# A change to a kernel

A Trainium2 kernel in Tile. Each change is traced through the code before it is run; then its result is given, and at the end why.

## The inputs

From the reference program:

~~~python
kernel_name = 'mk_macaron_d1_jaxref_r8_ac37a9'
_drawn_inputs = setup_inputs
def setup_inputs(seed: int=0):
    np.random.seed(seed)
    _w = jnp.asarray
    def _L0_attn_setup():
        import jax, jax.numpy as jnp
        import numpy as np
        D_MODEL = 128
        NUM_HEADS = 16
        D_K = D_MODEL // NUM_HEADS
        BATCH, SEQ = (2, 256)
        key = jax.random.key(seed)
        k = jax.random.split(key, 5)
        std = np.sqrt(2.0 / (D_MODEL + D_MODEL)).astype(np.float32)
        return {'x': jax.random.normal(k[0], (BATCH, SEQ, D_MODEL), dtype=jnp.float32), 'WQ': jax.random.normal(k[1], (D_MODEL, D_MODEL), dtype=jnp.float32) * std, 'WK': jax.random.normal(k[2], (D_MODEL, D_MODEL), dtype=jnp.float32) * std, 'WV': jax.random.normal(k[3], (D_MODEL, D_MODEL), dtype=jnp.float32) * std, 'WO': jax.random.normal(k[4], (D_MODEL, D_MODEL), dtype=jnp.float32) * std}
    _L0_attn_in = _L0_attn_setup()
    def _L0_ffn_setup():
        import jax, jax.numpy as jnp
        import numpy as np
        B, T, D, H, E, TOPK = (2, 256, 128, 256, 8, 2)
        key = jax.random.key(seed)
        ks = jax.random.split(key, 5)
        s_in = 1.0 / np.sqrt(D)
        s_hid = 1.0 / np.sqrt(H)
        return {'x': jax.random.normal(ks[0], (B, T, D), dtype=jnp.float32), 'gate_w': jax.random.normal(ks[1], (E, D), dtype=jnp.float32) * s_in, 'w1': jax.random.normal(ks[2], (E, H, D), dtype=jnp.float32) * s_in, 'w2': jax.random.normal(ks[3], (E, D, H), dtype=jnp.float32) * s_hid, 'w3': jax.random.normal(ks[4], (E, H, D), dtype=jnp.float32) * s_in}
    _L0_ffn_in = _L0_ffn_setup()
    _d = {'L0_attn_x': _L0_attn_in['x'], 'L0_attn_WQ': _L0_attn_in['WQ'], 'L0_attn_WK': _L0_attn_in['WK'], 'L0_attn_WV': _L0_attn_in['WV'], 'L0_attn_WO': _L0_attn_in['WO'], 'L0_ffn_gate_w': _L0_ffn_in['gate_w'], 'L0_ffn_w1': _L0_ffn_in['w1'], 'L0_ffn_w2': _L0_ffn_in['w2'], 'L0_ffn_w3': _L0_ffn_in['w3']}
    _x0 = _d['L0_attn_x']
    _d['L0_attn_x'] = jax.random.normal(jax.random.fold_in(jax.random.key(seed), 1), (16, 256, 128), dtype=_x0.dtype)
    del _x0
    return _d
def setup_inputs(seed=0):
    import zlib
    import numpy as np
    out = dict(_drawn_inputs(seed))
    spreads = {}
    factors = {}
    for name, (base, spread) in spreads.items():
        noise = np.random.default_rng([zlib.crc32(name.encode()), seed]).standard_normal(out[name].shape)
        drawn = base * np.exp(spread * noise) if base else spread * noise
        out[name] = jnp.asarray(drawn.astype(out[name].dtype))
    for name, factor in factors.items():
        out[name] = (out[name] * factor).astype(out[name].dtype)
    return out
~~~

## The kernel

This version passes the check below. Parts that the changes do not touch are left out, as marked.

~~~python
import itertools
from contextlib import ExitStack
from types import SimpleNamespace
import concourse.bass as bass
import concourse.tile as tile
from concourse import mybir
from concourse.bass import ts
from concourse.masks import make_identity
from concourse._compat import with_exitstack
FP = mybir.dt.float32
BF = mybir.dt.bfloat16
I32 = mybir.dt.int32
AF = mybir.ActivationFunctionType
ALU = mybir.AluOpType
AX = mybir.AxisListType
PSUM = bass.MemoryType.PSUM
P = 128
NB, SEQ, D = 16, 256, 128
NH, DK = 16, 8
NE, NHID = 8, 256
NHC = NHID // P
NG = NH // 4
SET = (0, 0, 0, 1)
FROM = ((0,) * 4, (DK,) * 4, (2 * DK,) * 4, (0, 0, DK, DK))
TOP = (24, 25, 26, 27)
BLK = 512
NBLK = NB * SEQ // BLK
TPB = BLK // P
NT = NB * SEQ // P
EPS = 1e-5
HT = NT // 2
JG = 3
NJG = 13
class InTurn:
    def __init__(self, *pools):
        self.pools = itertools.cycle(pools)
    def tile(self, *args, **kwargs):
        return next(self.pools).tile(*args, **kwargs)
class Part:
    def __init__(self, first, blocks, scratch):
        self.first, self.blocks = first, blocks
        self.ht = blocks * TPB
        self.nj = 2 * self.ht + NE - 1
        self.ng = -(-self.nj // JG)
        self.x, self.y = scratch
MASKED = -1e30
@with_exitstack
def macaron_kernel(
    ctx: ExitStack,
    tc: tile.TileContext,
    x: bass.AP,
    wq: bass.AP,
    wk: bass.AP,
    wv: bass.AP,
    wo: bass.AP,
    gate_w: bass.AP,
    w1: bass.AP,
    w3: bass.AP,
    w2: bass.AP,
    out: bass.AP,
):
    nc = tc.nc
    const = ctx.enter_context(tc.tile_pool(name="const", bufs=1))
    xpool = ctx.enter_context(tc.tile_pool(name="xpool", bufs=1))
    tpool = ctx.enter_context(tc.tile_pool(name="tpool", bufs=2))
    work = ctx.enter_context(tc.tile_pool(name="work", bufs=2))
    small = ctx.enter_context(tc.tile_pool(name="small", bufs=6))
    beginning = ExitStack()
    beginning.enter_context(
        tc.manual_schedule(
            engines={
                mybir.EngineType.PE,
                mybir.EngineType.Pool,
                mybir.EngineType.DVE,
                mybir.EngineType.Activation,
            }
        )
    )
    xs = []
    for t in range(NBLK):
        xs.append(xpool.tile([P, TPB, D], FP, tag=f"x{t}", name=f"x{t}"))
    def load_x(*blocks):
        for t in blocks:
            nc.sync.dma_start(
                out=xs[t], in_=x[ts(t, BLK), :].rearrange("(c p) d -> p c d", p=P)
            )
    def scratch(name, blocks):
        rows = Part(0, blocks, (None, None)).nj * P
        return tuple(tc.dram_tile([rows, D], FP, name=f"{name}_{s}") for s in "xy")
    places = [scratch(f"rows{i}", n) for i, n in enumerate((1, 3, 4))]
    ZW = 16
    zeros = const.tile([P, ZW * D], FP)
    nc.vector.memset(zeros, 0.0)
    def clear(i, queue=nc.sync):
        rows = places[i][0].rearrange("(p c) d -> p (c d)", p=P)
        n = rows.shape[1]
        for at in range(0, n, ZW * D):
            w = min(ZW * D, n - at)
            queue.dma_start(out=rows[:, at : at + w], in_=zeros[:, 0:w])
    gw_sb = const.tile([D, NE], FP)
    nc.scalar.dma_start(out=gw_sb, in_=gate_w)
    load_x(0, 1)
    clear(0)
    load_x(2, 3)
    w13_sb = const.tile([D, NE, 2, NHID], FP)
    w2_sb = const.tile([P, NHC, NE, D], FP)
    w13_f = w13_sb.rearrange("d e w h -> d (e w h)")
    w2_f = w2_sb.rearrange("p c e d -> p (c e d)")
    for n, w in enumerate((w1, w3)):
        nc.sync.dma_start(out=w13_sb[:, :, n, :], in_=w.rearrange("d (e h) -> d e h", h=NHID))
    nc.sync.dma_start(out=w2_sb, in_=w2)
    clear(1)
    load_x(4, 5, 6, 7)
    wq_in = const.tile([D, NG, 4, 32], FP)
    wk_in = const.tile([D, NG, 4, 32], FP)
    wv_sb = const.tile([D, D], FP)
    wo_sb = const.tile([D, D], FP)
    nc.sync.dma_start(out=wq_in.rearrange("d g i c -> d (g i c)"), in_=wq)
    nc.sync.dma_start(out=wk_in.rearrange("d g i c -> d (g i c)"), in_=wk)
    nc.sync.dma_start(out=wv_sb, in_=wv)
    nc.sync.dma_start(out=wo_sb, in_=wo)
    ident = const.tile([P, P], FP)
    make_identity(nc, ident)
    neg_half = const.tile([P, TPB], FP)
    nc.gpsimd.memset(neg_half, -0.5)
    rank = const.tile([P, HT, NE], FP)
    for e in range(NE):
        nc.gpsimd.memset(rank[:, :, e], float(NE - e))
    ones_b = const.tile([P, P], BF)
    nc.vector.memset(ones_b, 1.0)
    before_f = const.tile([P, P], FP)
    nc.gpsimd.memset(before_f, 1.0)
    nc.gpsimd.affine_select(
        out=before_f,
        in_=before_f,
        compare_op=ALU.is_gt,
        fill=0.0,
        base=0,
# ... lines 139 to 141 left out
    before_b = const.tile([P, P], BF)
    nc.vector.tensor_scalar(before_b, before_f, -1.0, None, ALU.add)
    zero8 = const.tile([P, NE], FP)
    nc.vector.memset(zero8, 0.0)
    goes_on = {}
    for blocks in (1, 3, 4):
        n = blocks * TPB
        go = const.tile([P, NE, n], FP, tag=f"goes_on{n}", name=f"goes_on{n}")
        nc.gpsimd.memset(go.rearrange("p e t -> p (e t)"), 1.0)
        nc.gpsimd.memset(go[:, :, 0], 0.0)
        goes_on[n] = go.rearrange("p e t -> p (e t)")
    jgrid_i = const.tile([1, NJG * 4, NE], I32)
    nc.gpsimd.iota(
        jgrid_i, pattern=[[JG, NJG], [1, 4], [0, NE]], base=0, channel_multiplier=0
    )
    jgrid = const.tile([1, NJG * 4, NE], FP)
    nc.vector.tensor_copy(jgrid, jgrid_i)
    logits = const.tile([P, NT, NE], FP)
    placed, mpads, tops, vaugs = [], [], [], []
    def cleared(shape, tag):
        t = const.tile(shape, FP, tag=tag, name=tag)
        names = " ".join("abcd"[: len(shape) - 1])
        nc.scalar.copy(t.rearrange(f"p {names} -> p ({names})"), zeros[:, 0:1024])
        return t
    def value_columns(i):
        vaugs.append(cleared([P, 2, NH, 32], f"vaug{i}"))
    def value_ones(i):
        va = vaugs[i]
        va6 = va.rearrange("p k (j m i) c -> p (k j) m i c", j=2, m=2)
        for m in range(2):
            nc.gpsimd.memset(va6[:, :, m, :, 16 * m + DK], 1.0)
    for i in range(2):
        mpads.append(cleared([P, 2, NG, 4, 32], f"mpad{i}")[:, :, 0 : NG // 2])
        tops.append(const.tile([P, NG, 4, 3], FP, tag=f"top{i}", name=f"top{i}"))
    for i in range(2):
        value_columns(i)
    def moments(t):
        return finished(moments_in_steps(t))
    def finished(steps):
        while True:
            try:
                next(steps)
            except StopIteration as e:
                return e.value
    def moments_in_steps(t):
        xt = xs[t]
        st = small.tile([P, TPB, 6], FP, tag="bnst", name="st")
        mv = small.tile([P, TPB, 2], FP, tag="bnmv", name="mv")
# ... lines 190 to 194 left out
        ve = small.tile([P, TPB], FP, tag="ve", name="ve")
        nc.vector.tensor_scalar(ve, mv[:, :, 1], EPS, None, ALU.add)
        rstd = small.tile([P, TPB], FP, tag="rstd", name="rstd")
        nc.gpsimd.tensor_tensor(rstd, ve, neg_half, ALU.pow)
        return mv, rstd
    def normed_in_steps(t, mv, rstd):
        less = small.tile([P, TPB], FP, tag="less", name="less")
        nc.vector.scalar_tensor_tensor(less, mv[:, :, 0], -1.0, rstd, ALU.mult, ALU.mult)
        yield
        xn = xpool.tile([P, TPB, D], FP, tag=f"xn{t}", name=f"xn{t}")
# ... lines 205 to 215 left out
    def normed_by_scalar(t, mv, rstd, shared=False):
        less = small.tile([P, TPB], FP, tag="less", name="less")
        nc.vector.scalar_tensor_tensor(less, mv[:, :, 0], -1.0, rstd, ALU.mult, ALU.mult)
        xn = xpool.tile([P, TPB, D], FP, tag=f"xn{t}", name=f"xn{t}")
        for c in range(TPB):
            if shared and c >= TPB // 2:
                nc.vector.tensor_scalar(
# ... lines 223 to 226 left out
                    ALU.subtract,
                    ALU.mult,
                )
                continue
# ... lines 231 to 238 left out
    def norm_in_steps(t):
        mv, rstd = yield from moments_in_steps(t)
        yield
        return (yield from normed_in_steps(t, mv, rstd))
    def transposed(t, xn, ps, cuts=1):
        pt = ps.tile([P, BLK], FP, tag="misc", name="pt")
        for c in range(TPB):
            nc.tensor.transpose(pt[:, ts(c, P)], xn[:, c, :], ident)
        xnT = tpool.tile([D, BLK], FP, tag=f"xnT{t % 2}", name=f"xnT{t}")
        for h in range(cuts):
            w = BLK // cuts
            nc.scalar.copy(xnT[:, ts(h, w)], pt[:, ts(h, w)])
        return xnT
    untaken = {}
    def gate_logits(t, xnT, ps, late=False):
        pl = ps.tile([P, TPB, NE], FP, tag="misc", name="pl")
        for c in range(TPB):
            nc.tensor.matmul(
                out=pl[:, c, :], lhsT=xnT[:, ts(c, P)], rhs=gw_sb, start=True, stop=True
            )
        untaken[t] = pl
        if not late:
            take_logits(t)
    def take_logits(t):
        nc.vector.tensor_copy(logits[:, ts(t, TPB), :], untaken.pop(t))
    def route(part, ps):
        return finished(route_in_steps(part, ps))
    def route_in_steps(part, ps, fine=False, placed_at=None):
        ht = part.ht
        full = [P, ht, NE]
        lg = logits[:, part.first * TPB : part.first * TPB + ht, :]
        def new(name, shape=full, dt=FP, bufs=2):
            if ht in shape:
                at = shape.index(ht)
                big = work.tile(
                    shape[:at] + [HT] + shape[at + 1 :], dt, tag=f"g_{name}", name=name, bufs=bufs
                )
                return big[tuple([slice(None)] * at + [slice(0, ht)])]
            return work.tile(shape, dt, tag=f"g_{name}", name=name, bufs=bufs)
        def over(v):
            return v.unsqueeze(2).to_broadcast(full)
        def first_max(v, n):
            m = new(f"m{n}", [P, ht])
            nc.vector.tensor_reduce(m, v, AX.X, ALU.max)
            r = new(f"r{n}")
            nc.vector.tensor_tensor(r, v, over(m), ALU.is_equal)
            if fine:
                yield
            nc.vector.tensor_tensor(r, r, rank[:, 0:ht, :], ALU.mult)
            rm = new(f"rm{n}", [P, ht])
            nc.vector.tensor_reduce(rm, r, AX.X, ALU.max)
            hot = new(f"hot{n}")
# ... lines 291 to 293 left out
        yield
        rest = new("rest")
        nc.vector.scalar_tensor_tensor(rest, hot1, -3.0e38, lg, ALU.mult, ALU.add)
        m2, hot2 = yield from first_max(rest, 2)
        yield
        bf = work.tile([P, NE * HT], BF, tag="g_both", name="both")[:, 0 : NE * ht]
        both = bf.rearrange("p (e t) -> p t e", e=NE)
        nc.vector.tensor_tensor(both, hot1, hot2, ALU.add)
        d = new("d", [P, ht])
        nc.vector.tensor_tensor(d, m2, m1, ALU.subtract)
        yield
        pp = (ps or pools["side"]).tile([P, 2, NE * ht], FP, tag="misc", name="pc")
        for n, w in enumerate((ones_b, before_b)):
            nc.tensor.matmul(out=pp[:, n, :], lhsT=w, rhs=bf, start=True, stop=True)
        sums = work.tile([P, NE * HT], FP, tag="g_sums", name="sums")[:, 0 : NE * ht]
        nc.vector.tensor_tensor_scan(sums, goes_on[ht], pp[:, 0, :], 0.0, ALU.mult, ALU.add)
        ahead = work.tile([P, NE * HT], FP, tag="g_ahead", name="ahead")[:, 0 : NE * ht]
        nc.vector.tensor_tensor(ahead, sums, pp[:, 1, :], ALU.add)
        yield
        count = sums[:, ht - 1 :: ht]
        ci = new("ci", [P, NE], I32)
        nc.vector.tensor_scalar(ci, count, float(P - 1), None, ALU.add)
        nc.vector.tensor_scalar(ci, ci, 7, None, ALU.arith_shift_right)
        nt = new("nt", [P, NE])
        nc.vector.tensor_copy(nt, ci)
        upto = new("upto", [P, NE])
        nc.vector.tensor_tensor_scan(upto, nt, zero8, 0.0, ALU.add, ALU.add)
        base = new("base", [P, NE])
        nc.vector.tensor_tensor(base, upto, nt, ALU.subtract)
        yield
        ex = new("ex", [P, ht])
        nc.scalar.activation(ex, d, AF.Exp)
        row = new("row")
        nc.vector.scalar_tensor_tensor(
            row,
            base.unsqueeze(1).to_broadcast(full),
            float(P),
            ahead.rearrange("p (e t) -> p t e", e=NE),
            ALU.mult,
            ALU.add,
        )
        rows = new("rows", [P, 2, ht])
        pick = new("pick")
        for n, hot in enumerate((hot1, hot2)):
            if fine and n:
                yield
            nc.vector.tensor_tensor(pick, hot, row, ALU.mult)
            nc.vector.tensor_reduce(rows[:, n, :], pick, AX.X, ALU.add)
        rowi = new("rowi", [P, 2, ht], I32, bufs=3)
        nc.vector.tensor_copy(rowi, rows)
        if placed_at is not None:
            placed_at(rowi)
        yield
        grid = [1, part.ng * 4, NE]
        past = work.tile([1, NJG * 4, NE], FP, tag="g_past", name="past")[:, 0 : part.ng * 4, :]
        nc.vector.tensor_tensor(
            past,
            jgrid[:, 0 : part.ng * 4, :],
            upto[0:1, :].unsqueeze(1).to_broadcast(grid),
            ALU.is_ge,
        )
        if fine:
            yield
        ej = work.tile([1, NJG * 4], FP, tag="g_ej", name="ej")[:, 0 : part.ng * 4]
        nc.vector.tensor_reduce(ej, past, AX.X, ALU.add)
        eji = work.tile([1, NJG * 4], I32, tag="g_eji", name="eji", bufs=3)
        nc.vector.tensor_scalar(eji[:, 0 : part.ng * 4], ej, float(NE - 1), None, ALU.min)
        den = new("den", [P, ht])
        nc.vector.tensor_scalar(den, ex, 2.0, 2.0, ALU.mult, ALU.add)
        c = new("c", [P, 2, ht], bufs=3)
        nc.vector.reciprocal(c[:, 0, :], den)
        nc.vector.tensor_tensor(c[:, 1, :], ex, c[:, 0, :], ALU.mult)
        return rowi, eji, c
    def scatter(part, xns, rowi):
        key = f"scatter{groups[0]}"
        groups[0] += 1
        for t in range(part.ht):
            for n in range(2):
                i = nc.gpsimd.indirect_dma_start(
                    out=part.x,
                    out_offset=bass.IndirectOffsetOnAxis(ap=rowi[:, n, t : t + 1], axis=0),
                    in_=xns[part.first + t // TPB][:, t % TPB, :],
                    in_offset=None,
                )
                apart(i, key)
                yield
    groups = [0]
    def apart(i, key):
        tc.declare_no_dep(i.ins, group=key, reason="rows of their own")
        tc.add_to_no_dep_group(key, i.ins)
    def experts(part, eji):
        loaded, xTs, gs, es, ws = {}, {}, {}, {}, {}
        ys = {}
        def tiles(g):
            return min(JG, part.nj - g * JG)
        def load(g):
            xg = work.tile([P, JG, D], FP, tag="xg", name="xg", bufs=3)
            n = tiles(g)
            nc.sync.dma_start(
                out=xg[:, 0:n, :],
                in_=part.x[g * JG * P : (g * JG + n) * P, :].rearrange("(c p) d -> p c d", p=P),
            )
            loaded[g] = xg
        def turn(g):
            _, es[g] = nc.values_load_multi_w_load_instructions(
                eji[0:1, 4 * g : 4 * g + tiles(g)],
                engines=[mybir.EngineType.PE, mybir.EngineType.DVE],
                min_val=0,
                max_val=NE - 1,
                skip_runtime_bounds_check_because="the values are held within the experts",
            )
            px = made.banks.x.tile([P, JG, P], FP, tag="x", name="px")
            xg = loaded.pop(g)
            for c in range(tiles(g)):
                nc.tensor.transpose(px[:, c, :], xg[:, c, :], ident)
            xT = work.tile([D, JG, P], FP, tag="xgT", name="xgT", bufs=2)
            nc.scalar.copy(xT[:, 0 : tiles(g), :], px[:, 0 : tiles(g), :])
            xTs[g] = xT
        def weigh(j):
            g, c = divmod(j, JG)
            wt = work.tile([D, 2 * NHC, P], FP, tag="wt", name="wt", bufs=3)
            nc.vector.tensor_copy(
                wt.rearrange("d k h -> d (k h)"),
                w13_f[:, bass.ds(es[g][c] * (2 * NHID), 2 * NHID)],
            )
            ws[j] = wt
        def hidden(j):
            g, c = divmod(j, JG)
            ph = made.banks.h.tile([P, 2, NHC, P], FP, tag="h", name="ph")
            wt = ws.pop(j)
            for k in range(2 * NHC):
                nc.tensor.matmul(
                    out=ph[:, k // NHC, k % NHC, :],
                    lhsT=wt[:, k, :],
                    rhs=xTs[g][:, c, :],
                    start=True,
                    stop=True,
                )
            gt = work.tile([P, NHC, P], FP, tag="gt", name="gt", bufs=4)
            if made.by_tanh:
                nc.scalar.activation(gt, ph[:, 0], AF.Tanh, scale=0.5)
            else:
                nc.scalar.activation(gt, ph[:, 0], AF.Silu)
            gs[j] = gt
            return ph
        def gated(j, ph):
            gt = gs[j]
            if made.by_tanh:
                nc.vector.scalar_tensor_tensor(gt, gt, 1.0, ph[:, 0], ALU.add, ALU.mult)
                nc.vector.scalar_tensor_tensor(gt, gt, 0.5, ph[:, 1], ALU.mult, ALU.mult)
            else:
                nc.vector.tensor_tensor(gt, gt, ph[:, 1], ALU.mult)
        def project(j):
            g, c = divmod(j, JG)
            if c == 0:
                ys[g] = made.banks.y.tile([P, JG, D], FP, tag="y", name="py")
            gt = gs.pop(j)
            for hc in range(NHC):
                nc.tensor.matmul(
                    out=ys[g][:, c, :],
                    lhsT=gt[:, hc, :],
                    rhs=w2_f[:, bass.ds(es[g][c] * D + hc * (NE * D), D)],
                    start=(hc == 0),
                    stop=(hc == NHC - 1),
                )
            if c == tiles(g) - 1:
                n = c + 1
                yg = work.tile([P, JG, D], FP, tag="yg", name="yg", bufs=3)
                nc.scalar.copy(yg[:, 0:n, :], ys.pop(g)[:, 0:n, :])
                nc.scalar.dma_start(
                    out=part.y[g * JG * P : (g * JG + n) * P, :].rearrange(
                        "(c p) d -> p c d", p=P
                    ),
                    in_=yg[:, 0:n, :],
                )
        def fetch():
            load(0)
            load(1)
        def begin(banks):
            made.banks = banks
            turn(0)
            weigh(0)
            weigh(1)
            made.begun = True
        def run():
            for j in range(part.nj + 2):
                made.at = j
                ph = hidden(j) if j < part.nj else None
                if j < part.nj and j % JG == 0:
                    g = j // JG
                    if g + 2 < part.ng:
                        load(g + 2)
                    if g + 1 < part.ng:
                        turn(g + 1)
                if j + 2 < part.nj:
                    weigh(j + 2)
                if ph is not None:
                    gated(j, ph)
                if 0 <= j - 2:
                    project(j - 2)
                yield
        made = SimpleNamespace(part=part, fetch=fetch, begin=begin, tiles=run(), begun=False, by_tanh=False)
        return made
    def combine(part, rowi, c, after_block):
        late = []
        def add():
            t, n, yt = late.pop(0)
            b, k = divmod(t, TPB)
            xt = xs[part.first + b]
            nc.vector.scalar_tensor_tensor(
                xt[:, k, :], yt, c[:, n, t : t + 1], xt[:, k, :], ALU.mult, ALU.add
            )
            if k == TPB - 1 and n == 1:
                after_block(part.first + b)
        for t in range(part.ht):
            for n in range(2):
                yt = work.tile([P, D], FP, tag="yt", name="yt", bufs=8)
                nc.gpsimd.indirect_dma_start(
                    out=yt,
                    out_offset=None,
                    in_=part.y,
                    in_offset=bass.IndirectOffsetOnAxis(ap=rowi[:, n, t : t + 1], axis=0),
                )
                late.append((t, n, yt))
                if len(late) > 4:
                    add()
                yield
        while late:
            add()
    tick = const.tile([P, 1], FP)
    def every_other(transfers):
        for _ in transfers:
            yield
            yield
    def psum(stack, name, bufs, side=None):
        return stack.enter_context(tc.tile_pool(name=name, bufs=bufs, space=PSUM, side=side))
    def expert_banks(stack, one, hidden, side=None):
        return SimpleNamespace(
            x=psum(stack, "ps_x", one, side),
            h=psum(stack, "ps_h", hidden, side),
            y=psum(stack, "ps_y", one, side),
        )
    def manual():
        return tc.manual_schedule(
            engines={
                mybir.EngineType.PE,
                mybir.EngineType.Pool,
                mybir.EngineType.DVE,
                mybir.EngineType.Activation,
            }
        )
    pools = {}
    def experts_of(
# ... lines 547 to 553 left out
        opened=None,
        ahead=True,
    ):
        following = None
        def transfer():
            nc.gpsimd.memset(tick, 0.0)
            return next(beside, done)
        done = object()
        with opened or ExitStack() as stack:
            one = 1 if side[1] else 2
            if opened is None:
                banks = expert_banks(stack, one, 3 if side[1] else 4)
            else:
                banks = work.banks
                more = psum(stack, "ps_h2", 2)
                banks.h = InTurn(banks.h, more)
            if side[0]:
                pools["first"], pools["banks"] = psum(stack, "ps_f", 1), side[0]
            if side[1]:
                pools["side"] = psum(stack, "ps_m", side[1])
            stack.enter_context(manual())
            if not work.begun:
                work.fetch()
                work.begin(banks)
            work.banks = banks
            for _ in work.tiles:
                j = work.at
                for _ in range(pulls(j)):
                    next(aside, None)
                for _ in range(rate(j) if j >= 2 else 0):
                    transfer()
                if j == work.part.nj:
                    for _ in aside:
                        pass
                    while ahead and transfer() is not done:
                        pass
                    if then is not None:
                        following = then()
                        following.fetch()
                        following.begin(banks)
            while transfer() is not done:
                pass
        return following
    def attention(after):
        NP = NH // 2
        normed, ahead, xns, routes = {}, {}, {}, []
        qps, kps, qms = {}, {}, {}
        moves = []
        routing = [False]
        def ready(t):
            ahead[t] = yield from norm_in_steps(t)
            yield
        def project(b):
            if b % 2 == 0:
                normed[b // 2] = transposed(b // 2, ahead[b // 2], pools["side"])
                yield
            xT = normed[b // 2][:, ts(b % 2, SEQ)]
            qp = qps[b] = work.tile([P, NG, SEQ], FP, tag="qp", name="qp", bufs=3)
            kp = kps[b] = work.tile([P, 2, SEQ], FP, tag="kp", name="kp", bufs=3)
            def columns(i, pp):
                nc.tensor.matmul(out=pp, lhsT=placed[i], rhs=xT, start=True, stop=True)
            def both():
                pp = pools["side"].tile([P, SEQ], FP, tag="misc", name="ppb")
                columns(2, pp)
                nc.scalar.activation(qp[:, NG - 1, :], pp, AF.Copy, scale=q_own[:, NG - 1 : NG])
                for to, of in ((0, P // 2), (P // 2, 0)):
                    to, of = slice(to, to + P // 2), slice(of, of + P // 2)
                    nc.scalar.activation(
                        kp[to, 1, :], pp[of, :], AF.Identity, bias=k_bias[to, 1:2]
                    )
            pp = pools["side"].tile([P, SEQ], FP, tag="misc", name="ppq")
            columns(0, pp)
            for j in range(NG - 1):
                nc.scalar.activation(qp[:, j, :], pp, AF.Copy, scale=q_own[:, j : j + 1])
            yield
            pp = pools["side"].tile([P, SEQ], FP, tag="misc", name="ppk")
            columns(1, pp)
            nc.scalar.activation(kp[:, 0, :], pp, AF.Identity, bias=k_bias[:, 0:1])
            yield
            both()
            yield
            va = vaugs[b % 3]
            pv = pools["side"].tile([P, 2, D], FP, tag="misc", name="pv")
            for kt in range(2):
                nc.tensor.matmul(
                    out=pv[:, kt, :], lhsT=xT[:, ts(kt, P)], rhs=wv_sb, start=True, stop=True
                )
            va6 = va.rearrange("p k (j m i) c -> p (k j) m i c", j=2, m=2)
            pv6 = pv.rearrange("p k (j m i c) -> p (k j) m i c", j=2, m=2, i=4)
            for m in range(2):
                nc.scalar.copy(va6[:, :, m, :, 16 * m : 16 * m + DK], pv6[:, :, m, :, :])
            yield
        def first_scores(b, p, s):
            j, i0 = p // 2, 2 * (p % 2)
            qp, kp = qps[b], kps[b]
            for to, q, k in ((slice(0, 256), 1, slice(0, 256)), (slice(256, 384), 0, slice(0, 128))):
                for u in range(2):
                    r = slice(32 * (i0 + u), 32 * (i0 + u) + 32)
                    nc.tensor.matmul(
                        out=s[u][:, to],
                        lhsT=qp[r, j, ts(q, P)],
                        rhs=kp[r, SET[j], k],
                        start=(q == 1),
                        stop=False,
                    )
                yield
        def second_scores(b, p, s):
            j, i0 = p // 2, 2 * (p % 2)
            qm, kp = qms[b], kps[b]
            for to, k, q in ((slice(0, 128), 1, slice(128, 256)), (slice(128, 384), 0, slice(0, 256))):
                for u in range(2):
                    r = slice(32 * (i0 + u), 32 * (i0 + u) + 32)
                    nc.tensor.matmul(
                        out=s[:, u, to],
                        lhsT=kp[r, SET[j], ts(k, P)],
                        rhs=qm[r, j, q],
                        start=True,
                        stop=True,
                    )
                yield
        def maxima(b, p, s):
            j, i0 = p // 2, 2 * (p % 2)
            for u in range(2):
                nc.tensor.matmul(
                    out=s[u][:, 128:384], lhsT=ident_b, rhs=mask_qk, start=False, stop=True
                )
            for u in range(2):
# ... lines 681 to 686 left out
        def weights(s):
            pT = work.tile([P, 2, 384], FP, tag="pT", name="pT", bufs=5)
# ... lines 689 to 700 left out
        def scores(b, p):
            s2 = pools["second"].tile([P, 2, 512], FP, tag="w", name="sw") if b >= 0 else None
            s1 = None
            if b + 1 < NB:
                s1 = [pools["first"].tile([P, 512], FP, tag="m", name="sm", bufs=pools["banks"]) for _ in range(2)]
# ... lines 706 to 713 left out
        def gather_tops(b, jj):
            m, top = mpads[b % 2], tops[b % 2]
            def cols(q):
                return m[:, q, jj, :, TOP[2 * jj] : TOP[2 * jj] + 2].rearrange("p i j -> p j i")
            g = slice(2 * jj, 2 * jj + 2)
            nc.vector.tensor_tensor(cols(1), top[:, g, :, 0], top[:, g, :, 1], ALU.max)
            nc.vector.tensor_copy(cols(0), top[:, g, :, 2])
        def fold(b, jj):
            m = mpads[b % 2]
            if jj == 0:
                qms[b] = work.tile([P, NG, SEQ], FP, tag="qm", name="qm")
            pm = pools["side"].tile([P, SEQ], FP, tag="misc", name="pm")
            for q in range(2):
                nc.tensor.transpose(
                    pm[:, ts(q, P)], m[:, q, jj, :, :].rearrange("p i c -> p (i c)"), ident
                )
            for j in range(2 * jj, 2 * jj + 2):
                nc.vector.scalar_tensor_tensor(
# ... lines 732 to 734 left out
                    qps[b][:, j, :],
                    ALU.mult,
                    ALU.add,
                )
        def values(b, j, pTs, o):
            va = vaugs[b % 3]
            for kt, at, q in ((0, slice(128, 384), slice(0, 256)), (1, slice(0, 128), slice(128, 256))):
                for i in range(4):
                    nc.tensor.matmul(
                        out=o[32 * i : 32 * i + 32, j // 2, q],
                        lhsT=va[:, kt, 4 * j + i, :],
                        rhs=pTs[i // 2][:, i % 2, at],
                        start=(j % 2 == 0 and kt == 0),
                        stop=(j % 2 == 1 and kt == 1),
                    )
        def finish(b, o):
            oT = work.tile([P, 2, SEQ], FP, tag="oT", name="oT")
            nc.scalar.copy(oT, o)
            yield
            pq = pools["side"].tile([P, 2, 2, P], FP, tag="misc", name="pq")
            for q in range(2):
                for jj in range(2):
                    nc.tensor.transpose(pq[:, q, jj, :], oT[:, jj, ts(q, P)], ident)
            heads = pq.rearrange("p q j (i m c) -> p (q j) i m c", i=4, m=2)
            rc = small.tile([P, 4, 4, 2], FP, tag="rc", name="rc")
            nc.vector.reciprocal(rc, heads[:, :, :, :, DK])
            on = work.tile([P, 2, D], FP, tag="on", name="on")
            on6 = on.rearrange("p q (j m i c) -> p (q j) m i c", j=2, m=2, i=4)
            for m in range(2):
                nc.vector.tensor_tensor(
                    on6[:, :, m, :, :],
                    heads[:, :, :, m, 0:DK],
                    rc[:, :, :, m].unsqueeze(3).to_broadcast([P, 4, 4, DK]),
                    ALU.mult,
                )
            yield
            pt = pools["side"].tile([D, SEQ], FP, tag="misc", name="pt_o")
            for q in range(2):
                nc.tensor.transpose(pt[:, ts(q, P)], on[:, q, :], ident)
            onT = work.tile([D, SEQ], FP, tag="onT", name="onT")
            nc.scalar.copy(onT, pt)
            yield
            po = pools["side"].tile([P, 2, D], FP, tag="misc", name="po")
            for q in range(2):
                nc.tensor.matmul(
                    out=po[:, q, :], lhsT=onT[:, ts(q, P)], rhs=wo_sb, start=True, stop=True
                )
            xb = xs[b // 2][:, ts(b % 2, 2), :]
            nc.vector.tensor_tensor(xb, xb, po, ALU.add)
            if b % 2:
# ... lines 785 to 793 left out
                part = after[h]
                if t == part.first + part.blocks - 1:
                    routing[0] = True
                    yield
                    def move(rowi):
                        moves[0] = itertools.chain(moves[0], scatter(part, xns, rowi))
                    routes.append(
                        (yield from route_in_steps(part, None, True, move))
                    )
                    routing[0] = False
        coming_blocks = [None]
        def opening():
# ... lines 806 to 818 left out
        def steps(transfers, last_batch):
            moves.append(every_other(transfers))
            PROJECT = ((3, 5, 7), (1, 3))
            VALUES = ((4, 7), (4, 7))
            BLOCK = ((), (2, 3, 5, 6, 7))
            ENDED = ((2, 3, 4, 6, 7), (3, 6, 7))
            OLDER = ((), (1, 2, 3, 4, 5))
            ended, older, last = iter(()), iter(()), None
            coming = iter(())
            for b in range(NB):
# ... lines 829 to 835 left out
                for p in range(NP):
# ... lines 837 to 840 left out
                    if p == 0:
                        gather_tops(b, 1)
                        if last is not None:
                            values(b - 1, NG - 1, *last)
                            older = itertools.chain(older, ended)
                            ended = finish(b - 1, last[1])
# ... lines 847 to 857 left out
                    if p in ENDED[odd]:
                        next(ended, None)
                    if p in OLDER[odd] or routing[0] or b == NB - 1:
                        next(older, None)
                    if p in BLOCK[odd]:
# ... lines 863 to 865 left out
                    if p and p % 2 == 0:
                        if o is None:
                            o = pools["out"].tile([P, 2, SEQ], FP, tag="o", name="o")
                        values(b, p // 2 - 1, pTs[p - 2 : p], o)
                last = (pTs[NP - 2 :], o)
            values(NB - 1, NG - 1, *last)
            ending = finish(NB - 1, last[1])
            next(ending)
            return itertools.chain(older, ended, ending)
        return opening, steps, routes, moves
    ahead = [Part(0, 1, places[0]), Part(1, 3, places[1]), Part(4, 4, places[2])]
    after = [Part(0, 4, places[2]), Part(4, 3, places[1]), Part(7, 1, places[0])]
    stats, xns, xnTs, routes = {}, {}, {}, []
    def normed(t):
        xns[t] = normed_by_scalar(t, *stats[t])
    with tc.tile_pool(name="ps_first", bufs=8, space=PSUM) as ps:
        def turned(t, cuts=1):
            xnTs[t] = transposed(t, xns[t], ps, cuts)
        def gate(t):
            gate_logits(t, xnTs[t], ps, late=True)
        def some(steps, n):
            for _ in range(n):
                next(steps)
        stats[0] = moments(0)
        m1 = moments_in_steps(1)
        next(m1)
        xns[0] = normed_by_scalar(0, *stats[0], shared=True)
        stats[1] = finished(m1)
        turned(0, 2)
# ... lines 895 to 917 left out
        for _ in scatter(ahead[0], xns, routes[0][0]):
# ... lines 919 to 931 left out
    ident_b = const.tile([P, P], BF)
    mask_f = const.tile([P, P], FP)
    mask_two = const.tile([P, 2, P], BF)
    mask_qk = mask_two.rearrange("p i c -> p (i c)")
    own4 = const.tile([P, 4], FP)
    k_bias = const.tile([P, 2], FP)
    q_own = const.tile([P, NG], FP)
    top_own = const.tile([P, NG], FP)
    def constants():
        nc.vector.tensor_copy(ident_b, ident)
        nc.gpsimd.memset(mask_f, 0.0)
        nc.gpsimd.affine_select(
# ... lines 944 to 954 left out
        yield
        rows4 = ident.rearrange("p (i c) -> p i c", c=32)
        for j in range(NG):
            nc.vector.tensor_reduce(top_own[:, j : j + 1], ident[:, TOP[j] :: 32], AX.X, ALU.add)
        nc.vector.tensor_reduce(k_bias[:, 0:1], top_own[:, 0:3], AX.X, ALU.add, negate=True)
        nc.vector.tensor_reduce(k_bias[:, 1:2], top_own[:, 3:4], AX.X, ALU.add, negate=True)
        yield
        for j in range(NG):
# ... lines 963 to 969 left out
        w_sb = const.tile([D, 3, 4, 32], FP, tag="w_placed", name="w_placed")
        nc.gpsimd.memset(w_sb, 0.0)
        for n, w_in in enumerate((wq_in, wk_in)):
            for j in range(NG - 1):
                at = FROM[j][0]
                nc.gpsimd.tensor_copy(w_sb[:, n, :, at : at + DK], w_in[:, j, :, 0:DK])
            for h in range(2):
                at, to = FROM[NG - 1][2 * h], 2 * (h ^ n)
                nc.gpsimd.tensor_copy(
                    w_sb[:, 2, to : to + 2, at : at + DK],
                    w_in[:, NG - 1, 2 * h : 2 * h + 2, 0:DK],
                )
# ... lines 982 to 984 left out
    def others():
        part = ahead[2]
        blocks = range(part.first, part.first + part.blocks)
        for s in range(part.blocks + 2):
            t = part.first + s
            if t in blocks:
                normed(t)
            if t + 2 in blocks:
                stats[t + 2] = moments(t + 2)
            if t - 1 in blocks:
# ... lines 995 to 1001 left out
    def following(moves):
        while True:
            if next(moves[0], 0) is None:
                yield
            elif len(left_routes) == len(after):
                return
            else:
                yield
    def back(part, route, after_block):
        return combine(part, route[0], route[2], after_block)
    def store(t):
        nc.sync.dma_start(
            out=out[ts(t, BLK), :].rearrange("(c p) d -> p c d", p=P), in_=xs[t]
        )
    none = lambda t: None
    opening, steps, left_routes, left_moves = attention(after)
    tiles = experts(ahead[0], routes[0][1])
    tiles = experts_of(
        tiles,
        second,
        others(),
        (0, 2),
        rate=lambda j: 2,
        then=lambda: experts(ahead[1], routes[1][1]),
    )
    tiles = experts_of(
        tiles,
        scatter(ahead[2], xns, routes[2][0]),
        constants(),
        rate=lambda j: 2,
        then=lambda: experts(ahead[2], routes[2][1]),
# ... lines 1033 to 1048 left out
    def last_batch():
        if not behind:
            right.close()
            pools["side"] = one
            behind.append(experts(after[0], left_routes[0][1]))
            behind[0].by_tanh = True
            behind[0].fetch()
            return None
        behind[0].begin(expert_banks(opened, 1, 2, "right"))
        return lambda: next(behind[0].tiles)
# ... lines 1059 to 1062 left out
    tiles = experts_of(
        behind[0],
        following(left_moves),
        ending,
        (0, 2),
        rate=lambda j: 2,
# ... lines 1069 to 1071 left out
    tiles = experts_of(
        tiles,
        back(after[0], left_routes[0], store),
        then=lambda: experts(after[2], left_routes[2][1]),
        ahead=False,
    )
# ... lines 1078 to 1083 left out
    for _ in back(after[2], left_routes[2], store):
        pass
def kernel(**inputs):
# ... lines 1087 to 1089 left out
    def given(name):
        return np.asarray(inputs[f"L0_{name}"])
    def heads(w):
        padded = np.zeros((D, NH, 32), w.dtype)
        padded[:, :, :DK] = w.reshape(D, NH, DK)
        return padded.reshape(D, NH * 32)
# ... lines 1096 to 1108 left out
    for name, a in laid.items():
        a = np.ascontiguousarray(a)
        arrays[f"in_{name}"] = a
        args.append(
            nc.dram_tensor(f"in_{name}", a.shape, mybir.dt.from_np(a.dtype), kind="ExternalInput").ap()
        )
    args.append(nc.dram_tensor("out_y", (NB * SEQ, D), FP, kind="ExternalOutput").ap())
# ... lines 1116 to 1120 left out
~~~

## The check

Each version is built for the chip and then run in the instruction-level simulator with its race detector on. The run must end, and the outputs must be finite and agree with the reference within bounds. A version can fail by a data race, a semaphore race, a deadlock, NaN or inf, wrong values, a read of memory that it has not written, or a refusal by the build. The simulator fills memory that was never written with NaN and refuses most reads of bytes that still belong to an earlier tile. Tile gives a tile its slot at its first write; tiles of one tag take their slots in the order in which the code first writes them, while other ready work may be reordered; a deadlock over slots is found when the kernel is built.

## Change 1, to the kernel above

~~~diff
--- before.py
+++ after.py
@@ -31,6 +31,7 @@
 HT = NT // 2
 JG = 3
 NJG = 13
+SPARE = 3
 class InTurn:
     def __init__(self, *pools):
         self.pools = itertools.cycle(pools)
@@ -40,8 +41,10 @@
     def __init__(self, first, blocks, scratch):
         self.first, self.blocks = first, blocks
         self.ht = blocks * TPB
-        self.nj = 2 * self.ht + NE - 1
+        self.most = 2 * self.ht + NE - 1
+        self.nj = self.most - SPARE
         self.ng = -(-self.nj // JG)
+        self.grid = -(-self.most // JG)
         self.x, self.y = scratch
 MASKED = -1e30
 @with_exitstack
@@ -85,7 +88,7 @@
                 out=xs[t], in_=x[ts(t, BLK), :].rearrange("(c p) d -> p c d", p=P)
             )
     def scratch(name, blocks):
-        rows = Part(0, blocks, (None, None)).nj * P
+        rows = Part(0, blocks, (None, None)).most * P
         return tuple(tc.dram_tile([rows, D], FP, name=f"{name}_{s}") for s in "xy")
     places = [scratch(f"rows{i}", n) for i, n in enumerate((1, 3, 4))]
     ZW = 16
@@ -344,20 +347,22 @@
         if placed_at is not None:
             placed_at(rowi)
         yield
-        grid = [1, part.ng * 4, NE]
-        past = work.tile([1, NJG * 4, NE], FP, tag="g_past", name="past")[:, 0 : part.ng * 4, :]
+        n = part.grid * 4
+        grid = [1, n, NE]
+        past = work.tile([1, NJG * 4, NE], FP, tag="g_past", name="past")[:, 0:n, :]
         nc.vector.tensor_tensor(
             past,
-            jgrid[:, 0 : part.ng * 4, :],
+            jgrid[:, 0:n, :],
             upto[0:1, :].unsqueeze(1).to_broadcast(grid),
             ALU.is_ge,
         )
         if fine:
             yield
-        ej = work.tile([1, NJG * 4], FP, tag="g_ej", name="ej")[:, 0 : part.ng * 4]
+        ej = work.tile([1, NJG * 4], FP, tag="g_ej", name="ej")[:, 0:n]
         nc.vector.tensor_reduce(ej, past, AX.X, ALU.add)
-        eji = work.tile([1, NJG * 4], I32, tag="g_eji", name="eji", bufs=3)
-        nc.vector.tensor_scalar(eji[:, 0 : part.ng * 4], ej, float(NE - 1), None, ALU.min)
+        eji = work.tile([1, NJG * 4 + 1], I32, tag="g_eji", name="eji", bufs=3)
+        nc.vector.tensor_scalar(eji[:, 0:n], ej, float(NE - 1), None, ALU.min)
+        nc.vector.tensor_copy(eji[:, NJG * 4 : NJG * 4 + 1], upto[0:1, NE - 1 : NE])
         den = new("den", [P, ht])
         nc.vector.tensor_scalar(den, ex, 2.0, 2.0, ALU.mult, ALU.add)
         c = new("c", [P, 2, ht], bufs=3)
@@ -466,6 +471,60 @@
                     ),
                     in_=yg[:, 0:n, :],
                 )
+        def rest():
+            counted = nc.values_load(
+                eji[0:1, NJG * 4 : NJG * 4 + 1],
+                min_val=0,
+                max_val=part.most,
+                skip_runtime_bounds_check_because="tiles are counted by the routing",
+            )
+            banks = made.banks
+            with tc.If(counted > part.nj):
+                for j in range(part.nj, part.most):
+                    at = 4 * (j // JG) + j % JG
+                    _, (e,) = nc.values_load_multi_w_load_instructions(
+                        eji[0:1, at : at + 1],
+                        engines=[mybir.EngineType.PE, mybir.EngineType.DVE],
+                        min_val=0,
+                        max_val=NE - 1,
+                        skip_runtime_bounds_check_because="the values are held within the experts",
+                    )
+                    rows = slice(j * P, (j + 1) * P)
+                    xg = work.tile([P, JG, D], FP, tag="xg", name="xg", bufs=3)
+                    nc.sync.dma_start(out=xg[:, 0, :], in_=part.x[rows, :])
+                    px = banks.x.tile([P, JG, P], FP, tag="x", name="px")
+                    nc.tensor.transpose(px[:, 0, :], xg[:, 0, :], ident)
+                    xT = work.tile([D, JG, P], FP, tag="xgT", name="xgT", bufs=2)
+                    nc.scalar.copy(xT[:, 0, :], px[:, 0, :])
+                    wt = work.tile([D, 2 * NHC, P], FP, tag="wt", name="wt", bufs=3)
+                    nc.vector.tensor_copy(
+                        wt.rearrange("d k h -> d (k h)"),
+                        w13_f[:, bass.ds(e * (2 * NHID), 2 * NHID)],
+                    )
+                    ph = banks.h.tile([P, 2, NHC, P], FP, tag="h", name="ph")
+                    for k in range(2 * NHC):
+                        nc.tensor.matmul(
+                            out=ph[:, k // NHC, k % NHC, :],
+                            lhsT=wt[:, k, :],
+                            rhs=xT[:, 0, :],
+                            start=True,
+                            stop=True,
+                        )
+                    gt = work.tile([P, NHC, P], FP, tag="gt", name="gt", bufs=4)
+                    nc.scalar.activation(gt, ph[:, 0], AF.Silu)
+                    nc.vector.tensor_tensor(gt, gt, ph[:, 1], ALU.mult)
+                    py = banks.y.tile([P, JG, D], FP, tag="y", name="py")
+                    for hc in range(NHC):
+                        nc.tensor.matmul(
+                            out=py[:, 0, :],
+                            lhsT=gt[:, hc, :],
+                            rhs=w2_f[:, bass.ds(e * D + hc * (NE * D), D)],
+                            start=(hc == 0),
+                            stop=(hc == NHC - 1),
+                        )
+                    yg = work.tile([P, JG, D], FP, tag="yg", name="yg", bufs=3)
+                    nc.scalar.copy(yg[:, 0, :], py[:, 0, :])
+                    nc.scalar.dma_start(out=part.y[rows, :], in_=yg[:, 0, :])
         def fetch():
             load(0)
             load(1)
@@ -492,7 +551,9 @@
                 if 0 <= j - 2:
                     project(j - 2)
                 yield
-        made = SimpleNamespace(part=part, fetch=fetch, begin=begin, tiles=run(), begun=False, by_tanh=False)
+        made = SimpleNamespace(
+            part=part, fetch=fetch, begin=begin, tiles=run(), rest=rest, begun=False, by_tanh=False
+        )
         return made
     def combine(part, rowi, c, after_block):
         late = []
@@ -591,6 +652,7 @@
                         following = then()
                         following.fetch()
                         following.begin(banks)
+            work.rest()
             while transfer() is not done:
                 pass
         return following
~~~

### Trace

1. The diff, hunk by hunk.
 - `SPARE = 3` is a new constant.
 - `Part`: `most` is the old `nj`, `nj` shrinks by 3, `ng` follows `nj`, and `grid` is the old `ng`.
 - `scratch` sizes DRAM rows by `most`.
 - `route_in_steps`: widths use `part.grid * 4`, `eji` grows to 53 int32, and column 52 receives `upto[0:1, 7:8]`.
 - `rest()` is new. It loads a register, opens an `If`, and runs three tiles through tags `xg`, `xgT`, `wt`, `gt`, `yg` and PSUM tags `x`, `h`, `y`. It reads `part.x` and writes `part.y`.
 - `made` gains `rest`, and `experts_of` calls `work.rest()` after its tile loop.

2. Counts. One block has ht = 4, so most = 15, nj = 12, ng = 4, grid = 5. Three blocks have ht = 12, so 31, 28, 10, 11. Four blocks have ht = 16, so 39, 36, 12, 13. The largest grid equals `NJG = 13`, so `jgrid[:, 0:n, :]` reaches column 51 at most. The scratch keeps 15, 31 and 39 tiles of 128 rows as before, and `clear` covers all of them in x.

3. Can a routed row lie beyond `most`? Assignments number 256·ht/128 = 2·ht whole tiles, and rounding eight experts up adds at most 7. Hence the total is at most `2 * ht + NE - 1`. The dropped tiles hold rows exactly when the total exceeds nj, and `counted > part.nj` tests that. `upto` is the inclusive sum of `nt`, so its element 7 is the total. With a mean excess near 4, the branch should be taken for some parts and skipped for others, so both paths matter.

4. Indices in `rest`. For nj = 28, j = 28, 29, 30 give `at` = 4·9+1 = 37, 38 and 4·10+0 = 40. `jgrid` holds 3g+i at 4g+i, so 37 → 28, 38 → 29, 40 → 30. For j = 38, `at` = 4·12+2 = 50, below 52. Column 52 lies outside `eji[:, 0:n]` and is written by its own FP to I32 `tensor_copy`. All these bytes are on partition 0 and are written before `values_load`. `(e,)` unpacks a list of one, consistent with `es[g][c]`.

5. The main loop with the smaller nj. With nj = 12, `load(0)`, `load(1)`, then `load(2)` at j = 0 and `load(3)` at j = 3; at j = 6, g + 2 = 4 is not below 4. With nj = 28 the last group is g = 9 with `tiles(9)` = 1, so `project(27)` has c = 0 = tiles−1 and stores one tile. Each yield happens nj + 2 times, and j reaches nj, so `then` still fires. Every `ys` is popped before the loop ends.

6. Slots: is there a deadlock when `rest` allocates after `following.begin(banks)`? At that point the following part holds `loaded[1]` in `xg` (its group 0 was consumed by `turn(0)`), one `xgT`, and two `wt`. Bufs are 3, 2 and 3, so 2, 1 and 1 slots are free. Each trip of `rest` needs one of each and its readers lie in the same trip: transpose for `xg`, hidden matmuls for `xT` and `wt`. Would strict rotation break this? Rotating slots would give the second `xT` the slot of the following part's live `xT`, whose reader comes after `rest`, and that would lock. The slots are allocated from a free pool at first write, so the second trip takes the slot that the first released. Trips 2 and 3 therefore proceed with one slot each. The margin for `wt` is exactly one, which suffices.

7. PSUM slots. `banks.x` may have one buffer: the following part's `px` is released by its copy into `xT`, and each trip of `rest` frees its `px` the same way. `banks.y` is empty after the last `project`. `banks.h`, also through `InTurn`, holds no unread tile, since `gated` read the last one. `gt` has 4 slots and `gs` is empty; `yg` has 3 slots, each freed by its DMA.

8. Accumulation groups in one bank. `ph` is 2·2·128 fp32 = 2 KiB, one bank, with each matmul `start=True, stop=True`, so clearing bits harms no partial sum. `py` gets one start/stop pair in `[:, 0, :]`, with nothing else open in its own bank. The DMAs touch SBUF and DRAM only, and the DVE op takes one PSUM input, `ph[:, 1]`. All operands are legal.

9. Is `part.x` complete and `part.y` written in time? The scatter of a part is issued before its `fetch`. The no-dependence group contains only that part's scatters, so the plain read by `nc.sync.dma_start` still depends on them. Gathers in `back(after[0], ...)` are traced in the call after the one that ran `after[0]`, hence after its `rest`. The calls around 1033 to 1048 and 1078 to 1083 are left out, so the same arrangement for the other parts is not visible there.

10. Unwritten y rows when the branch is skipped: are rows nj·128 and up gathered? `rowi` names only rows inside tiles below the total, which is then at most nj. The gather's source AP is all of `part.y`, but only indexed rows are moved. Untouched rows stay out of the output.

11. Numerics. `rest` uses `AF.Silu` even where `by_tanh` is set; 0.5·(tanh(h/2)+1)·h is the same function. It costs at most a table switch, not a value. `gt` times `ph[:, 1]` matches the other path.

12. Lifetime of `eji`, bufs=3. `rest` reads column 52 later than the last `turn`. The fourth `eji` is written by the first attention routing, after the calls for `ahead[0]` and `ahead[1]`; the sixth needs `ahead[2]` to be done, and it is routed near the last batch. The placement of the `ahead[2]` call is in left-out lines, but `opening` precedes `steps`, and the slots look free in order.

13. The `If` itself. It is scheduled as one unit, so nothing from outside mixes in. `counted` is loaded by `values_load` with no engine list, so each engine appears to hold the value. The following part's `es[0]` registers are loaded before the branch and used after it; the trips inside load their own. Some builder risk remains for a branch beside a manual engine order.

14. Weighing. No printed line leads to a race, a missing write or a wrong index. The riskiest new access is the second `xT` and `wt` allocation while the following part holds its own. It is closed by free-slot allocation and by `rhs=xT[:, 0, :]` and `lhsT=wt[:, k, :]` in the same trip. The expectation is a pass; a slot deadlock or a problem at the branch is the leading alternative.

Verdict before the run: it passes the check (chance of passing: 66 in 100).

### Result

The version deadlocked.

~~~text
DeadlockException: Deadlock detected!
Tile xg_1055 (needed by I-1050, BassTileConditionalBlock from kernel.py::482) is waiting for a slot of tag 'xg' (without tag= or offset=, a tile's tag is its name) of pool 'work' (bufs=3); only 1 of that tag's slots is held (by xg_1016), but this control-flow block can't start until as many are free as its body uses.
If the tiles on a line above must be live at the same time, raise bufs= for their tag or give some of them another tag.
  line 1178, in kernel: with tile.TileContext(nc) as tc:
~~~

## Trying a fix

I-1050, the `If` block at line 482, waits for `xg_1055`. The message says that a block starts only when as many slots are free as its body uses. The body of `with tc.If(counted > part.nj)` creates three `xg` tiles, one per trip. With bufs=3 and `xg_1016` held, two are free. The holder is likely `load(1)` of the following part, fetched before `work.rest()` and read only by its `turn(1)` afterwards, so it cannot leave. Change 1 put all trips into one block; step 6 counted slots per trip. The same slip holds for `xgT` (three tiles, bufs=2, one held) and `wt` (three, bufs=3, two held). The block's demand can be brought down to one per tag. One `If` per tile does that for every tag; more `xg` slots would mend one only.

~~~diff
--- before.py
+++ after.py
@@ -480,6 +480,6 @@
             )
             banks = made.banks
-            with tc.If(counted > part.nj):
-                for j in range(part.nj, part.most):
+            for j in range(part.nj, part.most):
+                with tc.If(counted > j):
                     at = 4 * (j // JG) + j % JG
                     _, (e,) = nc.values_load_multi_w_load_instructions(
~~~

Each block now asks for one slot per tag, against two free `xg`, one `xgT` and one `wt`; the PSUM tags drain before it. Tile j holds rows exactly when `counted > j`, so no needed tile is skipped. Three branches per part replace one, and the margin for `xgT` and `wt` is nil. Registers live across branches, or a fault at a branch under the manual order, could still show. Chance of passing: 70 in 100.

The patched version passed the check.

The run confirms that one `If` per tile clears the deadlock; it does not test `xgT` and `wt` apart, and the patched version was not run on a chip. The patch cures the fault for the check: each block's demand falls. It gives up the single branch for three per part. Creating each tag's tile once, ahead of the loop, is another place to mend. That `xg_1016` comes from `load(1)` remains likely.

## Why change 1 failed

The rule is that Tile schedules an `If` as one unit: its body's slots must be free before it starts, so releases between trips inside it do not help it to start. Nor can a tile be released whose reader is ordered after the block.

Before the change, the same kinds of tiles were created in straight-line code, where each took its slot at its own first write, as soon as an earlier reader had released one. With nothing bundled into a block, the prefetch of the following part could hold slots across the end of the current one.

On a chip. The build stops while the instructions are being ordered, so no program exists and nothing reaches a chip.

The trace in hindsight. Step 6 went wrong. It counted correctly ("2, 1 and 1 slots are free") but assumed that "the second trip takes the slot that the first released", as in straight-line code. Step 13 stated that the `If` "is scheduled as one unit" and never carried that into the slot count.

Step 7 reasoned the same way for PSUM: "each trip of `rest` frees its `px`". Three `px` and three `py` tiles are created in one block, with `banks.x` and `banks.y` at one or two buffers. The message names only `xg`, and no run tested those tags alone; in the patched version each block creates one of each. Step 14 closed the riskiest access by "free-slot allocation"; slots do come from a free pool, but what an earlier trip of the block releases does not count when the block is to start. It did name a slot deadlock as the leading alternative.

To carry over. When a change puts tiles inside a `tc.If` body, count every tile that the body creates per tag, all trips of a Python loop included. Where instructions ordered after the block still hold tiles of that tag, such as a prefetch made before it, compare the count with `bufs` minus those tiles.
